# A change to a kernel

A Trainium2 kernel in raw Bass. Each change is traced through the code before it is run; then its result is given, and at the end why.

## The inputs

From the reference program:

~~~python
kernel_name = 'mk_decoder_postln_d2_seqx_r8_577a51'
~~~

The reference program's inputs, by name, type and shape:

~~~text
x: float32 [8, 256, 128]
ctx_1024: float32 [8, 512, 128]
L0_attn_ln_att_g: float32 [128]
L0_attn_ln_att_b: float32 [128]
L0_attn_ln_ffn_g: float32 [128]
L0_attn_ln_ffn_b: float32 [128]
L0_attn_att_time_decay: float32 [128]
L0_attn_att_time_first: float32 [128]
L0_attn_att_mix_k: float32 [128]
L0_attn_att_mix_v: float32 [128]
L0_attn_att_mix_r: float32 [128]
L0_attn_att_wk: float32 [128, 128]
L0_attn_att_wv: float32 [128, 128]
L0_attn_att_wr: float32 [128, 128]
L0_attn_att_wo: float32 [128, 128]
L0_attn_ffn_mix_k: float32 [128]
L0_attn_ffn_mix_r: float32 [128]
L0_attn_ffn_wk: float32 [128, 512]
L0_attn_ffn_wv: float32 [512, 128]
L0_attn_ffn_wr: float32 [128, 128]
L0_xattn_q_w: float32 [128, 128]
L0_xattn_k_w: float32 [128, 128]
L0_xattn_norm_w: float32 [128]
L0_xattn_gate_w: float32 [128, 128]
L0_xattn_gate_b: float32 [128]
L0_ffn_Wr: float32 [8, 128]
L0_ffn_W1: float32 [8, 128, 512]
L0_ffn_b1: float32 [8, 512]
L0_ffn_Wo: float32 [512, 128]
L0_ffn_bo: float32 [128]
L0_ffn_gamma: float32 [128]
L0_ffn_beta: float32 [128]
L1_attn_W_attn: float32 [128, 384]
L1_attn_b_attn: float32 [384]
L1_attn_W_proj: float32 [128, 128]
L1_attn_b_proj: float32 [128]
L1_xattn_Wq: float32 [1024, 128]
L1_xattn_bq: float32 [1024]
L1_xattn_Wk: float32 [1024, 128]
L1_xattn_bk: float32 [1024]
L1_xattn_Wv: float32 [1024, 128]
L1_xattn_bv: float32 [1024]
L1_xattn_Wo: float32 [128, 1024]
L1_ffn_Wr: float32 [128, 8]
L1_ffn_br: float32 [8]
L1_ffn_W1: float32 [8, 128, 512]
L1_ffn_b1: float32 [8, 512]
L1_ffn_W2: float32 [8, 512, 128]
L1_ffn_b2: float32 [8, 128]
~~~

## The kernel

This version passes the check below. Parts that the changes do not touch are left out, as marked.

~~~python
from contextlib import ExitStack
import concourse.bass as bass
from concourse import mybir
F32 = mybir.dt.float32
BF16 = mybir.dt.bfloat16
U32 = mybir.dt.uint32
ALU = mybir.AluOpType
ACT = mybir.ActivationFunctionType
AX = mybir.AxisListType
P = 128
D = 128
BATCH, SEQ, CTX = 8, 256, 512
GROUP = 2
ITERS = BATCH // GROUP
TOK = GROUP * SEQ
TT = TOK // P
# ... lines 17 to 21 left out
E = 8
# ... lines 23 to 30 left out
CAP = max(1, int(SEQ / E * 1.25))
SLOTS = E * CAP
# ... lines 33 to 60 left out
):
    with ExitStack() as stack:
# ... lines 63 to 76 left out
        PARTS = 3
        b1_parts = sb("b1_parts", [PARTS * E, LIN], BF16)
# ... lines 79 to 99 left out
        before = sb("before", [P, P], BF16)
# ... lines 101 to 108 left out
        iota_e = sb("iota_e", [P, PARTS * E])
        iota_ei = sb("iota_ei", [P, PARTS * E], mybir.dt.int32)
        iota_c = sb("iota_c", [P, CAP])
        iota_ci = sb("iota_ci", [P, CAP], mybir.dt.int32)
# ... lines 113 to 140 left out
        X = sb("X", [P, TT, D])
# ... lines 142 to 168 left out
        lg = sb("lg", [P, TT, E])
        top = sb("top", [P, TT, E])
        topi = sb("topi", [P, TT, E], U32)
        topf = sb("topf", [P, TT, 2])
        onehot = sb("onehot", [P, TT, PARTS * E])
        ohT = sb("ohT", [PARTS * E, TOK], BF16)
# ... lines 175 to 219 left out
        ex1 = sb("ex1", [P, TT, E])
        esum = sb("esum", [P, TT])
        einv = sb("einv", [P, TT])
        A = sb("A", [P, TT, E])
        A_bf = sb("A_bf", [P, TT, E], BF16)
        posA = sb("posA", [P, TT, E])
        disp = mix_c(TT, SLOTS)
# ... lines 227 to 229 left out
        hid = mix_c(2, HT, GROUP * CAP)
# ... lines 231 to 241 left out
        ps = stack.enter_context(nc.psum_tensor("ps", [P, 8, 512], F32))
# ... lines 243 to 279 left out
        ctxT_ps, ctxT_ready = semaphore("ctxT_ps"), semaphore("ctxT_ready")
# ... lines 281 to 288 left out
        route_ps, onehot_ready = semaphore("route_ps"), semaphore("onehot_ready")
# ... lines 290 to 302 left out
        q_ps, k_ps, vx_ps = semaphore("q_ps"), semaphore("k_ps"), semaphore("vx_ps")
        q_ready, k_ready = semaphore("q_ready"), semaphore("k_ready")
# ... lines 305 to 310 left out
        r1_ps, e1_arg, e1_exp = semaphore("r1_ps"), semaphore("e1_arg"), semaphore("e1_exp")
        two_hot, pos_ps, disp_ready = semaphore("two_hot"), semaphore("pos_ps"), semaphore("disp_ready")
# ... lines 313 to 412 left out
        def _(pe):
            def keep_awake(b, count):
                for _ in range(count):
                    pe.transpose(ps[:, b, 2 * P:3 * P], ident[:, :], ident[:, :])
# ... lines 417 to 424 left out
            def turn_x(it, n, between=0):
                for seq in range(GROUP):
                    if seq:
                        keep_awake(6, between)
                    pe.wait_ge(layer_done, it * (LAYERS * GROUP) + (n - 1) * GROUP + seq + 1)
                    turn_seq(X, XT_BANKS[n - 1][seq], seq).then_inc(xT_ps, 1)
# ... lines 431 to 461 left out
            keep_awake(5, 20)
# ... lines 463 to 523 left out
            def first_recurrent(n):
# ... lines 525 to 532 left out
                keep_awake(5, 26)
# ... lines 534 to 540 left out
                pe.wait_ge(ctxT_ready, n * 2 + 1)
                project_k(5, 0, 0)
                first_turn(2)
                pe.wait_ge(ctxT_ready, n * 2 + 2)
                project_k(5, 1, 1)
                project_v(5, 2, 0)
# ... lines 547 to 551 left out
                project_v(5, 3, 1)
                pe.wait_ge(consts_ready, 1)
            def memory(it):
                project_k(6, 1, 0)
                pe.wait_ge(rf_ready, it + 1)
                project_v(6, 7, 0)
                turn_x(it, 1)
                project_k(6, 5, 1)
                pe.wait_ge(xw_ready, it + 1)
                pe.matmul(bank(3), qk_fold[:, :], OT[:, :], start=True, stop=True).then_inc(qp_ps, 1)
                keys_read(it, 6, 0)
# ... lines 563 to 580 left out
                def turn_probs(t):
                    pe.wait_ge(lg_exp, it * TT + t + 1)
                    if t == 0:
                        keys_read(it, 6, 1)
# ... lines 585 to 589 left out
                def values(t):
                    b, tq = t // QT, t % QT
                    if t == 0:
                        values_read(it, 6, 1)
# ... lines 594 to 612 left out
                values_read(it, 6, 0)
                token_major(7, XT, gwT[:, :]).then_inc(gate_ps, 1)
                project_v(6, 6, 1)
# ... lines 616 to 626 left out
                project_k(7, 2, 0)
                project_k(7, 3, 1)
                project_v(7, 4, 0)
                project_v(7, 5, 1)
                project_k(0, 1, 0)
            def mixture_top1(it):
                turn_x(it, 2)
                keys_read(it, 7, 0)
                project_k(0, 2, 1)
                turned_x_read(it, 2, 0)
                keys_read(it, 0, 0)
                for t in range(TT):
                    if t == QT:
                        turned_x_read(it, 2, 1)
                    last = pe.matmul(ps[:, 1, t * E:(t + 1) * E], XT[:, t * P:(t + 1) * P], wr0T[:, :],
                                     start=True, stop=True)
                last.then_inc(route_ps, 1)
# ... lines 644 to 665 stand in the diff
                        values_read(it, 0, 1)
                    for h in range(HT):
                        last = pe.matmul(bank(acc[h]), w1a[:, e, h * P:(h + 1) * P], XE[:, e % 2, :],
                                         start=(e == 0), stop=(e == E - 1))
                        if e == E - 1:
                            last.then_inc(pre_ps, 1)
                    h = e - 2
                    if 0 <= h < HT:
                        if h == 0:
                            pe.wait_ge(b1_placed, 32)
                        pe.matmul(bank(acc[h]), b1_parts[:, h * P:(h + 1) * P], ohT[:, :], start=False, stop=False)
                    if e + 2 < E:
                        pick_rows(e + 2)
                pe.wait_ge(inter_ready, it * HT + HT - 1)
                for t in range(TT):
# ... lines 681 to 687 left out
                project_k(1, 3, 0)
                project_k(1, 4, 1)
                project_v(1, 5, 0)
                project_v(1, 6, 1)
                project_k(4, 7, 0)
                keys_read(it, 1, 0)
                project_k(4, 3, 1)
                keys_read(it, 1, 1)
                project_v(4, 4, 0)
                values_read(it, 1, 0)
                project_v(4, 5, 1)
            def project_q(it, j, b):
                pe.matmul(bank(b), xwT[:, 0, j, :], XT[:, :], start=True, stop=True).then_inc(q_ps, 1)
            def project_k(j, b, seq):
                pe.matmul(bank(b), xwT[:, 1, j, :], ctxT[:, seq * CTX:(seq + 1) * CTX], start=True, stop=True)\
                    .then_inc(k_ps, 1)
            def project_v(j, b, seq):
                for k in range(KT):
                    c = seq * KT + k
                    last = pe.matmul(ps[:, b, k * P:(k + 1) * P], ctxT[:, c * P:(c + 1) * P], xwT[:, 2, j, :],
                                     start=True, stop=True)
                last.then_inc(vx_ps, 1)
            def keys_read(it, j, seq):
                pe.wait_ge(k_ready, it * (2 * PAIRS) + K_ORDER.index((j, seq)) + 1)
            def values_read(it, j, seq):
                pe.wait_ge(vx_ready, it * (2 * PAIRS) + V_ORDER.index((j, seq)) + 1)
            def sparse_attention(it):
                turn_x(it, 3)
                values_read(it, 1, 1)
                project_v(3, 6, 0)
                keys_read(it, 4, 1)
# ... lines 719 to 723 left out
                values_read(it, 3, 0)
# ... lines 725 to 737 left out
                def mask_scores(u):
                    if u >= 2:
                        pe.wait_ge(s_arg, it * UNITS + u - 1)
                    for s in (2 * (u % 2), 2 * (u % 2) + 1):
                        pe.matmul(bank(s), ident_bf[:, :], causal[:, :].unsqueeze(1).to_broadcast([P, QUAD, P]),
# ... lines 743 to 811 left out
                keep_awake(5, 5)
# ... lines 813 to 834 left out
                project_v(2, 3, 1)
                project(1)
                project_k(2, 4, 1)
                project_k(3, 5, 1)
                project_v(2, 7, 0)
            def cross_attention(it, more_groups=True):
# ... lines 841 to 848 left out
                def turn_probs(j, t):
                    for h in range(2):
                        pe.wait_ge(c_exp, it * (NS * PAIRS) + j * NS + 2 * t + h + 1)
                        if h == 0:
# ... lines 853 to 857 left out
                            else:
                                keys_read(it, 3, 1)
# ... lines 860 to 933 left out
                values_read(it, 2, 0)
# ... lines 935 to 939 left out
                project_v(3, 6, 1)
                keys_read(it, 0, 1)
                scores(0, 0)
                values_read(it, 3, 1)
# ... lines 944 to 953 left out
                        if t % QT == QT - 1:
                            values(j, t // QT)
                project_out(PAIRS - 1, [1], 4)
                if more_groups:
                    pe.wait_ge(wo_added, (it + 1) * (PAIRS - 1))
                    rec_project(it + 1, 2, 7)
                keep_awake(6, 14 if more_groups else 22)
            def mixture_top2(it, more=True):
                turn_x(it, 5, between=3)
                keep_awake(6, 3)
                for t in range(TT):
                    if t % QT == 0:
                        turned_x_read(it, 5, t // QT)
                    last = pe.matmul(ps[:, 1, t * E:(t + 1) * E], XT[:, t * P:(t + 1) * P], wr1[:, :],
                                     start=True, stop=True)
# ... lines 969 to 980 stand in the diff
                    if t % QT:
                        pe.matmul(o, ones_bf[:, :], A_bf[:, t - 1, :], start=True, stop=False)
# ... lines 983 to 995 stand in the diff
                                         stop=(tq == QT - 1))
                    last.then_inc(xb_ps, 1)
                def turn_comb():
                    pe.wait_ge(comb_ready, it + 1)
                    if more:
                        pe.wait_ge(kvr_ready, (it + 1) * 3 + 3)
                    for k in range(SB):
                        for t in range(TT):
                            n = min(P, SLOTS - k * P)
# ... lines 1005 to 1010 stand in the diff
                    for h in range(HT):
                        last = pe.matmul(ps[:, e % 2, h * W:(h + 1) * W], w1b[:, e, h * P:(h + 1) * P],
                                         xb[:, :, e * CAP:(e + 1) * CAP], start=True, stop=True)
                    last.then_inc(hid_ps, 1)
                def down(e):
                    pe.wait_ge(hid_ready, it * E + e + 1)
                    if e >= 2:
                        pe.wait_ge(y_ready, it * E + e - 1)
                    for h in range(HT):
                        last = pe.matmul(ps[:, 2 + e % 2, 0:W], w2b[:, e, h, :], hid[:, e % 2, h, :],
# ... lines 1021 to 1029 stand in the diff
                        rec_attend(it + 1)
                    down(e)
                    if e == 0:
                        turn_comb()
                    if more and e == 1:
                        pe.wait_ge(combT_ready, it + 1)
                        rec_turn(it + 1, 2, 5)
                    if more and 3 <= e < 3 + HT // 2:
                        rec_widen(it + 1, 2 * (e - 3))
                        rec_widen(it + 1, 2 * (e - 3) + 1)
                    if more and e == 5:
                        rec_gate(it + 1)
                    if more and e == 6:
                        rec_narrow(it + 1, 0)
                if more:
                    rec_narrow(it + 1, 1)
                else:
                    keep_awake(0, 3)
# ... lines 1048 to 1066 left out
            def group(it, more=True):
# ... lines 1068 to 1070 left out
                cross_attention(it, more)
                mixture_top2(it, more)
            first_recurrent(0)
            for it in range(ITERS):
                group(it, more=it < ITERS - 1)
        @block.scalar
        def _(act):
# ... lines 1078 to 1099 left out
            def ctx_turned(n, b):
                for g in range(2):
                    act.wait_ge(ctxT_ps, n * 2 + g + 1)
                    copy(ctxT[:, g * 512:(g + 1) * 512], bank(b + g)).then_inc(ctxT_ready, 1)
# ... lines 1104 to 1117 left out
            def rec_receptance(n, b):
                act.wait_ge(kvr_ps, n * 3 + 3)
                act.activation(rS[:, :, :], seqs(b), ACT.Sigmoid).then_inc(kvr_ready, 1)
# ... lines 1121 to 1133 left out
            def first_recurrent(n):
# ... lines 1135 to 1144 left out
                rec_receptance(n, 4)
                set_up(1)
                act.wait_ge(wT_sb, 2)
                copy(xbv_wide, cols[:, R_XBV:R_XBV + PAIRS].unsqueeze(2).to_broadcast([P, PAIRS, P])).then_inc(cols_ready, 1)
# ... lines 1149 to 1152 left out
                for seq in range(GROUP):
                    keys(n, 5, seq, seq)
                context_values(n, 5, 2, 0)
# ... lines 1156 to 1158 left out
                context_values(n, 5, 3, 1)
            def keys(it, j, b, seq):
                act.wait_ge(k_ps, it * (2 * PAIRS) + K_ORDER.index((j, seq)) + 1)
                act.activation(keys_of(j, seq), bank(b), ACT.Identity, bias=col(R_BK + j)).then_inc(k_ready, 1)
            def context_values(it, j, b, seq):
                act.wait_ge(vx_ps, it * (2 * PAIRS) + V_ORDER.index((j, seq)) + 1)
                copy(values_of(j, seq), tiles(b)).then_inc(vx_ready, 1)
            def memory(it):
                act.activation(decay_e[:, :], col(R_DECAY), ACT.Exp)
                for seq in range(GROUP):
                    act.wait_ge(layer_done, it * (LAYERS * GROUP) + seq + 1)
                    for t in range(seq * QT, (seq + 1) * QT):
                        last = act.activation(alpha[:, t, :], X[:, t, :], ACT.Square, scale=float(D) ** -0.5,
# ... lines 1172 to 1175 left out
                keys(it, 6, 1, 0)
# ... lines 1177 to 1181 left out
                keys(it, 6, 5, 1)
                context_values(it, 6, 7, 0)
# ... lines 1184 to 1190 left out
                context_values(it, 6, 6, 1)
# ... lines 1192 to 1194 left out
                    copy(probT[:, 0, 0:n], psf[:, 4 * 512:4 * 512 + n]).then_inc(pT_ready, 1)
                    if t == 0:
                        exps(1)
                    if t + 2 < TT:
                        exps(t + 2)
                    if t == QT:
                        act.wait_ge(gate_sum, it + 1)
                        act.activation(alpha[:, :, :], alpha[:, :, :], ACT.Sigmoid).then_inc(alpha_ready, 1)
                keys(it, 7, 2, 0)
                keys(it, 7, 3, 1)
                context_values(it, 7, 4, 0)
                context_values(it, 7, 5, 1)
                keys(it, 0, 1, 0)
            def mixture_top1(it):
                x_turned(it, 2)
# ... lines 1210 to 1219 stand in the diff
                keys(it, 1, 3, 0)
                keys(it, 1, 4, 1)
                context_values(it, 1, 5, 0)
                context_values(it, 1, 6, 1)
                keys(it, 4, 7, 0)
                keys(it, 4, 3, 1)
                context_values(it, 4, 4, 0)
                context_values(it, 4, 5, 1)
            def sparse_attention(it):
                act.wait_ge(cols_ready, 6)
                x_turned(it, 3)
                context_values(it, 3, 6, 0)
                act.wait_ge(qkv_ps, it * 4 + 1)
                act.activation(qT[:, :], bank(1), ACT.Identity, bias=battq_scaled[:, 0:1], scale=float(HD) ** -0.5)\
                    .then_inc(qk_ready, 1)
# ... lines 1235 to 1276 left out
                context_values(it, 2, 3, 1)
            def cross_attention(it, more_groups=True):
# ... lines 1279 to 1312 left out
                        if t == 2 and j in (3, 4) and more_groups:
                            rec_projected(it + 1, j - 3, 7)
                        if t in (1, 2) and j in (5, 6) and more_groups:
                            rec_exp(it + 1, 2 * (j - 5) + t - 1)
                keys(it, 2, 4, 1)
                keys(it, 3, 5, 1)
                context_values(it, 2, 7, 0)
                x_turned(it, 4)
                queries(0)
                context_values(it, 3, 6, 1)
                exps(0, 0, 0)
                exps(0, 0, 1)
                for j in range(PAIRS):
                    pair(j)
                keep_context(PAIRS - 1, 1)
# ... lines 1328 to 1345 stand in the diff
                    for k in range(SB):
                        n = min(P, SLOTS - k * P)
                        last = copy(combT[0:n, k, :], ps[0:n, 5 + k, :])
                    last.then_inc(combT_ready, 1)
                def relu(e):
                    act.wait_ge(hid_ps, it * E + e + 1)
                    for h in range(HT):
                        last = act.activation(hid[:, e % 2, h, :], ps[:, e % 2, h * W:(h + 1) * W], ACT.Relu,
                                              bias=col(R_B1 + e * HT + h))
                    last.then_inc(hid_ready, 1)
                relu(0)
                for e in range(E):
                    if e + 1 < E:
                        relu(e + 1)
                    act.wait_ge(y_ps, it * E + e + 1)
                    act.activation(yT[:, :, e * CAP:(e + 1) * CAP],
# ... lines 1362 to 1365 left out
                    if more and e == 1:
                        rec_turned(it + 1, 2, 5, R_FLNG, R_FLNB)
                    if more and 3 <= e < 3 + HT // 2:
                        rec_rectify(it + 1, 2 * (e - 3))
                        rec_rectify(it + 1, 2 * (e - 3) + 1)
                    if more and e == 5:
# ... lines 1372 to 1378 left out
            def group(it, more=True):
# ... lines 1380 to 1382 left out
                cross_attention(it, more)
                mixture_top2(it, more)
# ... lines 1385 to 1387 left out
            group(ITERS - 1, more=False)
        @block.gpsimd
        def _(pool):
# ... lines 1391 to 1407 left out
            pool.iota(iota_ei[:, :], pattern=[[0, PARTS], [1, E]], base=0, channel_multiplier=0)
            pool.iota(iota_ci[:, :], pattern=[[1, CAP]], base=1, channel_multiplier=0)
            pool.drain()
            def masks():
# ... lines 1412 to 1416 left out
                for dst, src in ((ident_bf, ident), (causal, causal_f), (before, before_f), (iota_e, iota_ei),
                                 (iota_c, iota_ci)):
# ... lines 1419 to 1424 left out
            def head_constants():
                strips = head_mask[:, :].rearrange("p (s i) -> p s i", i=QUAD)
                pool.tensor_tensor(quad_mask[:, :], strips[:, 0, :], strips[:, 1, :], ALU.add)
# ... lines 1428 to 1430 left out
                pool.tensor_copy(head_ones[:, :, :], head_mask[:, :].unsqueeze(2).to_broadcast([P, NH, CB]))
                for s in range(2, STRIPS):
                    pool.drain()
                    pool.tensor_tensor(quad_mask[:, :], quad_mask[:, :], strips[:, s, :], ALU.add)
# ... lines 1435 to 1451 left out
            def rec_value_mix():
                for z, r in ((zv, R_MV), (zr, R_MR)):
                    pool.tensor_tensor(z[:, :, :], dT[:, :, :], col(r).unsqueeze(2).to_broadcast([P, GROUP, SEQ]), ALU.mult)
                    pool.drain()
                    pool.tensor_tensor(z[:, :, :], z[:, :, :], hT[:, :, 0:SEQ], ALU.add).then_inc(vr_mix_ready, 1)
# ... lines 1457 to 1468 left out
            def rec_weighted_values(n):
                pool.wait_ge(wkv_exp, n * 4 + 2)
                pool.tensor_tensor(b2v[:, :, :], ex[1][:, :, :], vS[:, :, :], ALU.mult).then_inc(b2v_ready, 1)
            def rec_own_values(n):
                pool.wait_ge(wkv_exp, n * 4 + 4)
                pool.tensor_tensor(bv_[:, :, :], ex[3][:, :, :], vS[:, :, :], ALU.mult)
            def rec_numerator(n):
                pool.wait_ge(p_ready, n + 1)
                pool.tensor_tensor(t_num[:, :, :], ex[2][:, :, :], p_num[:, :, 0:SEQ], ALU.mult)
                pool.drain()
                pool.tensor_tensor(t_num[:, :, :], t_num[:, :, :], bv_[:, :, :], ALU.add)
            def rec_numerator_gated(n):
                pool.drain()
                pool.wait_ge(kvr_ready, n * 3 + 3)
                pool.tensor_tensor(t_num[:, :, :], t_num[:, :, :], rS[:, :, :], ALU.mult).then_inc(tnum_ready, 1)
            def split_biases():
                pool.wait_ge(b1_loaded, 16)
                for part in (b1_parts[0:E, :], b1_mid[:, :]):
                    pool.tensor_copy(part, b1_rest)
                    pool.drain()
                    pool.tensor_copy(b1_part, part)
# ... lines 1490 to 1494 left out
            def group(it, more=True):
                for seq in range(GROUP):
                    pool.wait_ge(ssq_ready, it * GROUP + seq + 1)
                    r = slice(seq * QT, (seq + 1) * QT)
                    pool.tensor_tensor(ssq_eps[:, r], ssq[:, r], eps_rms[:, r], ALU.add)
# ... lines 1500 to 1504 left out
                for t in range(TT):
                    last = pool.tensor_tensor(nTok[:, t, :], NHAT[:, t, :], normw_bc[:, :], ALU.mult)
                last.then_inc(ntok_ready, 1)
                rstd_of(it, 1)
                if it == 0:
                    pool.wait_ge(onehot_ready, 1)
# ... lines 1511 to 1513 left out
                def keys_of_tile(n):
                    t = SP_ORDER[n]
                    pool.tensor_tensor(km[n % 2].rearrange("p (i k) -> p i k", i=QUAD),
                                       kT[:, t * P:(t + 1) * P].unsqueeze(1).to_broadcast([P, QUAD, P]),
                                       quad_mask[:, :].unsqueeze(2).to_broadcast([P, QUAD, P]), ALU.mult)\
                        .then_inc(km_ready, 1)
                pool.wait_ge(km_first, it + 1)
                for b in range(GROUP):
                    k0 = b * SEQ + P - CB
                    last = pool.tensor_tensor(far_keys[:, b, :].rearrange("p (h c) -> p h c", c=CB),
                                              kT[:, k0:k0 + CB].unsqueeze(1).to_broadcast([P, NH, CB]),
                                              head_mask[:, :].unsqueeze(2).to_broadcast([P, NH, CB]), ALU.mult)
# ... lines 1526 to 1529 left out
                for i in range(QUAD):
                    last = pool.tensor_tensor(VQ[i].rearrange(by_head, h=NH), V[:, :, :].rearrange(by_head, h=NH),
                                              quad_heads[:, i:i + 1, :].unsqueeze(3).to_broadcast([P, TT, NH, HD]),
                                              ALU.mult)
                last.then_inc(vq_ready, 1)
                pool.wait_ge(s_ps, it * UNITS + 2)
                keys_of_tile(2)
                pool.tensor_tensor(NHAT[:, :, :], X[:, :, :], bproj_bc[:, :].unsqueeze(1).to_broadcast([P, TT, D]),
                                   ALU.add).then_inc(base_ready, 1)
                pool.wait_ge(s_ps, it * UNITS + 4)
                keys_of_tile(3)
                rstd_of(it, 4)
                if more:
                    rec_rstd(it + 1, 1)
                    rec_token_change(it + 1)
                    rec_value_mix()
                    rec_key_differences(it + 1)
                    rec_weighted_values(it + 1)
                    rec_own_differences(it + 1)
                    rec_own_values(it + 1)
# ... lines 1550 to 1556 stand in the diff
                    rec_rstd(it + 1, 3)
                else:
                    rstd_of(it, 6)
            rec_rstd(0, 1)
            masks()
            pool.wait_ge(den_ready, 1)
            rec_numerator(0)
            rec_numerator_gated(0)
            head_constants()
            expert_rows()
            rec_rstd(0, 2)
            pool.wait_ge(wT_sb, N_SETUP)
            rec_rstd(0, 3)
            for it in range(ITERS):
                group(it, more=it < ITERS - 1)
        @block.vector
        def _(dve):
            def tiles_of(seq):
                return range(seq * QT, (seq + 1) * QT)
            def half_of(view, seq):
                return view[:, seq * QT:(seq + 1) * QT, :]
            def moments(src, seq):
                for t in tiles_of(seq):
                    dve.bn_stats(bn[:, t, 0:6], src[:, t, :])
                dve.drain()
                for t in tiles_of(seq):
                    last = dve.bn_aggr(mv[:, t, :], bn[:, t, :])
                return last
            def normalised(src, dst, seq):
                for t in tiles_of(seq):
                    last = dve.tensor_scalar(dst[:, t, :], src[:, t, :], mv[:, t, 0:1], rstd[:, t:t + 1],
                                             ALU.subtract, ALU.mult)
# ... lines 1589 to 1605 left out
            def token_shift(z, r, done):
                for b in range(GROUP):
                    last = dve.scalar_tensor_tensor(out=z[:, b, :], in0=dT[:, b, :], scalar=col(r),
                                                    in1=hT[:, b, 0:SEQ], op0=ALU.mult, op1=ALU.add)
# ... lines 1610 to 1626 left out
            def rec_running_max(n):
                dve.wait_ge(kvr_ready, n * 3 + 1)
                for b in range(GROUP):
                    last = dve.tensor_tensor_scan(o_max[:, b, 1:SEQ + 1], w_bc[:, :], kS[:, b, :], -1e38, ALU.add, ALU.max)
                last.then_inc(o_max_ready, 1)
            def rec_first_max():
                for b in range(GROUP):
                    last = dve.scalar_tensor_tensor(out=o_new[:, b, :], in0=kS[:, b, :], scalar=col(R_FIRST),
                                                    in1=o_max[:, b, 0:SEQ], op0=ALU.add, op1=ALU.max)
                last.then_inc(o_new_ready, 1)
            def rec_key_sum(n):
                dve.wait_ge(wkv_exp, n * 4 + 2)
                for b in range(GROUP):
                    dve.tensor_tensor_scan(q_den[:, b, 1:SEQ + 1], ex[0][:, b, :], ex[1][:, b, :], 0.0, ALU.mult, ALU.add)
            def rec_value_sum(n):
                dve.wait_ge(b2v_ready, n + 1)
                for b in range(GROUP):
                    last = dve.tensor_tensor_scan(p_num[:, b, 1:SEQ + 1], ex[0][:, b, :], b2v[:, b, :], 0.0,
                                                  ALU.mult, ALU.add)
                last.then_inc(p_ready, 1)
            def rec_denominator(n):
                dve.drain()
                dve.wait_ge(wkv_exp, n * 4 + 4)
                dve.tensor_tensor(t_den[:, :, :], ex[2][:, :, :], q_den[:, :, 0:SEQ], ALU.mult)
                dve.drain()
                dve.tensor_tensor(t_den[:, :, :], t_den[:, :, :], ex[3][:, :, :], ALU.add)
                dve.drain()
            def rec_inverse(b):
                dve.reciprocal(rec[:, b, :], t_den[:, b, :])
            def rec_wkv(n):
                dve.drain()
                dve.wait_ge(tnum_ready, n + 1)
                dve.tensor_tensor(rec[:, :, :], rec[:, :, :], t_num[:, :, :], ALU.mult).then_inc(wkv_ready, 1)
            def rec_second_norm(n):
                dve.wait_ge(att_ps, n + 1)
                for seq in range(GROUP):
                    dve.tensor_tensor(half_of(X1, seq), half_of(X0, seq), half_of(tiles(4), seq), ALU.add)
# ... lines 1664 to 1671 left out
            def rec_feed(n, last_use_of_x=None):
                for h in range(HT):
                    dve.wait_ge(kf_relu, n * HT + h + 1)
                    dve.tensor_tensor(big2[:, h, :], big[:, h, :], big[:, h, :], ALU.mult).then_inc(kf_ready, 1)
                dve.tensor_tensor(X1[:, :, :], X1[:, :, :], X0[:, :, :], ALU.add)
                dve.wait_ge(rf_ready, n + 1)
                for seq in range(GROUP):
                    dve.wait_ge(ffn_ps, n * GROUP + seq + 1)
                    h = half_of(rf, seq)
                    dve.tensor_tensor(h, h, half_of(tiles(5 + seq), seq), ALU.mult)
                    dve.drain()
                    dve.tensor_tensor(h, h, half_of(X1, seq), ALU.add)
                    dve.drain()
                    moments(rf, seq).then_inc(rvar_ready, 1)
                rec_normalised(n, 3, rf, X, layer_done, last_use_of_x)
            def mixed_weights(w, row, done):
                dve.tensor_scalar(own_w[w], (wk, wv, wr)[w][:, :], col(row), None, ALU.mult)
# ... lines 1689 to 1692 left out
            def first_max(b):
                return dve.tensor_tensor_scan(o_max[:, b, 1:SEQ + 1], w_bc[:, :], kS[:, b, :], -1e38, ALU.add, ALU.max)
            def first_columns():
# ... lines 1696 to 1698 left out
                dve.tensor_scalar(decay_w[:, :], decay_e[:, :], -1.0, None, ALU.mult).then_inc(cols_ready, 1)
                mixed_weights(1, R_MV, vr_mix_ready)
                dve.tensor_scalar(w_bc[:, :], w_bc[:, :], decay_w[:, 0:1], None, ALU.add).then_inc(cols_ready, 1)
                mixed_weights(2, R_MR, vr_mix_ready)
            def other_columns():
                dve.wait_ge(wT_sb, 2)
                dve.tensor_scalar(bq_scaled[:, :], cols[:, R_BQ:R_BQ + PAIRS], float(DK) ** -0.5, None, ALU.mult)\
                    .then_inc(cols_ready, 1)
                dve.tensor_scalar(battq_scaled[:, :], col(R_BATT), float(HD) ** -0.5, None, ALU.mult)\
                    .then_inc(cols_ready, 1)
            def first_recurrent(n):
# ... lines 1710 to 1722 left out
                dve.tensor_tensor(b2v[:, :, :], ex[1][:, :, :], vS[:, :, :], ALU.mult).then_inc(b2v_ready, 1)
                rec_value_sum(n)
                dve.wait_ge(wkv_exp, 4)
                dve.tensor_tensor(bv_[:, :, :], ex[3][:, :, :], vS[:, :, :], ALU.mult)
# ... lines 1727 to 1735 left out
            def memory(it):
                for seq in range(GROUP):
                    dve.wait_ge(rms_ready, it * GROUP + seq + 1)
                    for t in tiles_of(seq):
                        last = dve.tensor_scalar(NHAT[:, t, :], X[:, t, :], rms_inv[:, t:t + 1], None, ALU.mult)
                    last.then_inc(nhat_ready, 1)
                dve.tensor_scalar(lg_scale[:, :], rms_inv[:, :], float(D) ** -0.5, None, ALU.mult)
# ... lines 1743 to 1746 left out
                for t in range(TT):
                    n, lo = CTX + (t % QT + 1) * P, 2 * (t % 2) * 512
                    dve.wait_ge(lg_ps, it * TT + t + 1)
                    dve.tensor_reduce(lg_nmax[:, t:t + 1], psf[:, lo:lo + n], AX.X, ALU.max, negate=True)
                    dve.drain()
                    dve.tensor_tensor(nmax[:, t:t + 1], lg_nmax[:, t:t + 1], lg_scale[:, t:t + 1], ALU.mult)\
                        .then_inc(lg_max, 1)
                    if t == 1:
                        dve.wait_ge(gate_ps, it + 1)
                        dve.tensor_tensor(alpha[:, :, :], tiles(7), gate_bc[:, :].unsqueeze(1).to_broadcast([P, TT, D]),
                                          ALU.add).then_inc(gate_sum, 1)
                dve.wait_ge(lg_exp, it * TT + TT)
                dve.reciprocal(rinv[:, 0:TT], rsum[:, 0, 0:TT])
                dve.drain()
                dve.wait_ge(out_stored, it * 16 + 1)
                def gated(seq):
                    y = half_of(Y, seq)
                    dve.wait_ge(av_ps, it * GROUP + seq + 1)
                    for t in tiles_of(seq):
                        dve.scalar_tensor_tensor(out=Y[:, t, :], in0=ps[:, 6 + seq, t * D:(t + 1) * D],
                                                 scalar=rinv[:, t:t + 1], in1=X[:, t, :], op0=ALU.mult,
# ... lines 1768 to 1773 left out
                    dve.wait_ge(alpha_ready, it + 1)
                    dve.tensor_tensor(y, y, half_of(alpha, seq), ALU.mult)
                    dve.drain()
                    dve.scalar_tensor_tensor(out=y, in0=half_of(X, seq), scalar=2.0, in1=y, op0=ALU.mult, op1=ALU.add)
                    dve.drain()
                layer_norm(it, 1, gated, Y, X, layer_done)
            def mixture_top1(it):
                dve.wait_ge(route_ps, it + 1)
                dve.tensor_copy(lg[:, :, :], ps[:, 1, 0:TT * E].rearrange("p (t e) -> p t e", t=TT))
                dve.drain()
                for t in range(TT):
                    dve.max(top[:, t, :], lg[:, t, :])
                dve.drain()
                for t in range(TT):
                    dve.max_index(topi[:, t, :], top[:, t, :], lg[:, t, :])
# ... lines 1789 to 1797 stand in the diff
                    dve.tensor_tensor(XE[:, e % 2, :], XT[:, :], bank(3 + e % 2), ALU.mult).then_inc(xe_ready, 1)
                for t in range(TT):
                    dve.tensor_tensor(NHAT[:, t, :], X[:, t, :], bo_bc[:, :], ALU.add)
                    dve.tensor_tensor(X1[:, t, :], X[:, t, :], beta_bc[:, :], ALU.add)
                dve.memset(bn_eps, 1e-12 * D)
                dve.drain()
                for seq in range(GROUP):
                    dve.wait_ge(moe_ps, it * GROUP + seq + 1)
                    dve.tensor_tensor(half_of(Y, seq), half_of(NHAT, seq), half_of(tiles(1 + seq), seq), ALU.add)
                    dve.drain()
                    moments(Y, seq).then_inc(var_ready, 1)
                    dve.drain()
                    for t in tiles_of(seq):
                        dve.scalar_tensor_tensor(out=Y[:, t, :], in0=Y[:, t, :], scalar=mv[:, t, 0:1],
                                                 in1=gamma_bc[:, :], op0=ALU.subtract, op1=ALU.mult)
                dve.memset(bn_eps, 1e-5 * D)
                dve.drain()
                def post_normalised(seq):
                    dve.wait_ge(rstd_ready, it * (LNS * GROUP) + GROUP + seq + 1)
                    for t in tiles_of(seq):
                        dve.scalar_tensor_tensor(out=Y[:, t, :], in0=Y[:, t, :], scalar=rstd[:, t:t + 1],
                                                 in1=X1[:, t, :], op0=ALU.mult, op1=ALU.add)
                    dve.drain()
                layer_norm(it, 3, post_normalised, Y, X, layer_done)
            def sparse_attention(it):
                def unit(u):
# ... lines 1824 to 1828 left out
                    dve.tensor_reduce(nm, scored, AX.X, ALU.max, negate=True)
# ... lines 1830 to 1835 left out
                    dve.tensor_tensor(SP_[u % 2], scored, nm.unsqueeze(2).to_broadcast([P, 2 * QUAD, P]), ALU.add)\
                        .then_inc(s_arg, 1)
                def far(n):
                    b = SP_ORDER[n] // QT
                    by_key = "p (h c) -> p h c"
                    dve.tensor_tensor(G[:, b, :].rearrange(by_key, c=CB), far_scores[:, b, :].rearrange(by_key, c=CB),
                                      s_nmax[:, n, :].unsqueeze(2).to_broadcast([P, NH, CB]), ALU.add).then_inc(g_arg, 1)
                def divided(n):
# ... lines 1844 to 1846 left out
                    dve.reciprocal(kT[:, r], ps[:, o, P:2 * P])
                    dve.drain()
                    dve.tensor_tensor(qT[:, r], ps[:, o, 0:P], kT[:, r], ALU.mult).then_inc(oT_ready, 1)
                def add_attention(seq):
                    dve.wait_ge(proj_ps, it * GROUP + seq + 1)
                    dve.tensor_tensor(half_of(Y, seq), half_of(NHAT, seq), half_of(tiles(1 + seq), seq), ALU.add)
                    dve.drain()
                    moments(Y, seq).then_inc(var_ready, 1)
                def attended(seq):
                    dve.wait_ge(rstd_ready, it * (LNS * GROUP) + 3 * GROUP + seq + 1)
                    normalised(Y, X, seq).then_inc(layer_done, 1)
                dve.wait_ge(xT_ready, (it * LAYERS + 3) * GROUP)
                for b in range(GROUP):
                    last = dve.tensor_copy(XTg[:, b, :, :], XT[:, b * SEQ + P - CB:b * SEQ + P].unsqueeze(1)
                                           .to_broadcast([P, NH, CB]))
# ... lines 1862 to 1864 left out
                for i in range(QUAD):
                    last = dve.tensor_scalar(km[0][:, i * P:(i + 1) * P], kT[:, t * P:(t + 1) * P], quad_mask[:, i:i + 1],
                                             None, ALU.mult)
                last.then_inc(km_first, 1)
                dve.wait_ge(qkv_ps, it * 4 + 4)
                dve.tensor_tensor(V[:, :, :], tiles(7), bv_bc[:, :].unsqueeze(1).to_broadcast([P, TT, D]), ALU.add)
                dve.tensor_tensor(Vgb.rearrange("p b h d -> p b (h d)"),
                                  ps[:, 6, 0:GROUP * D].rearrange("p (b d) -> p b d", b=GROUP),
                                  bv_bc[:, :].unsqueeze(1).to_broadcast([P, GROUP, D]), ALU.add).then_inc(v_ready, 1)
                for u in range(UNITS):
                    unit(u)
                    if u == 0:
                        dve.tensor_tensor(Vg.rearrange("p b (h d) -> p b h d", h=NH), Vgb,
                                          head_mask[:, :].unsqueeze(2).unsqueeze(1).to_broadcast([P, GROUP, NH, HD]),
                                          ALU.mult)
                        dve.wait_ge(far_ready, it + 1)
                        dve.tensor_reduce(far_nmax[:, :, :], far_scores.rearrange("p b (h c) -> p b h c", c=CB), AX.X,
# ... lines 1882 to 1892 left out
            def cross_attention(it, more_groups=True):
                def row_max(j, s):
                    dve.wait_ge(c_ps, it * (NS * PAIRS) + j * NS + s + 1)
                    dve.tensor_reduce(nmax[:, s:s + 1], bank(s % 4), AX.X, ALU.max, negate=True)\
# ... lines 1897 to 1900 left out
                def add_products(j, h, tiles_, b):
                    for t in tiles_:
                        last = dve.scalar_tensor_tensor(out=X1[:, t, :], in0=ps[:, b, t * D:(t + 1) * D],
                                                        scalar=cross_inv[:, j % 2, 2 * t + h:2 * t + h + 1], in1=X1[:, t, :],
                                                        op0=ALU.mult, op1=ALU.add)
                    return last
                def add_early(j, h, b):
                    if h == 0:
                        dve.wait_ge(wo_ps, it * (PAIRS + 2) + j + 1)
                    for t in tiles_of(0):
                        o = (h * QT + t % QT) * D
                        dve.scalar_tensor_tensor(out=X1[:, t, :], in0=ps[:, b, o:o + D],
                                                 scalar=cross_inv[:, j % 2, 2 * t + h:2 * t + h + 1], in1=X1[:, t, :],
                                                 op0=ALU.mult, op1=ALU.add)
# ... lines 1915 to 1941 left out
                def pair(j):
# ... lines 1943 to 1954 left out
                    if last_pair:
                        add_early(j - 1, 1, 7)
                        dve.wait_ge(wo_ps, it * (PAIRS + 2) + j + 1)
                        add_products(j - 1, 0, tiles_of(1), 0)
# ... lines 1959 to 1962 left out
                    if last_pair:
                        dve.drain()
                        add_products(j - 1, 1, tiles_of(1), 1).then_inc(wo_added, 1)
# ... lines 1966 to 1968 left out
                    dve.reciprocal(cross_inv[:, j % 2, :], rsum[:, j % 2, :])
                    dve.drain()
                dve.drain()
                dve.tensor_tensor(X1[:, :, :], X[:, :, :], xbv_out[:, :].unsqueeze(1).to_broadcast([P, TT, D]), ALU.add)
# ... lines 1973 to 1976 left out
                def add_last(seq):
                    dve.wait_ge(wo_ps, it * (PAIRS + 2) + PAIRS + 1 + seq)
                    for h in range(2):
                        add_products(PAIRS - 1, h, tiles_of(seq), 2 + 2 * seq + h)
                        dve.drain()
                for seq in range(GROUP):
                    add_last(seq)
                    moments(X1, seq).then_inc(var_ready, 1)
                for seq in range(GROUP):
                    dve.wait_ge(rstd_ready, it * (LNS * GROUP) + 4 * GROUP + seq + 1)
                    normalised(X1, X, seq).then_inc(layer_done, 1)
            def mixture_top2(it, more=True):
                if more:
                    rec_denominator(it + 1)
                dve.wait_ge(r1_ps, it + 1)
                dve.tensor_tensor(lg[:, :, :], ps[:, 1, 0:TT * E].rearrange("p (t e) -> p t e", t=TT),
                                  br_bc[:, :].unsqueeze(1).to_broadcast([P, TT, E]), ALU.add)
                dve.drain()
# ... lines 1995 to 2020 stand in the diff
                dve.drain()
                def slots(m, t):
# ... lines 2023 to 2032 stand in the diff
                        last = dve.tensor_tensor(slots(comb, t), slots(disp, t), per_expert(ex1, t), ALU.mult)
                    last.then_inc(comb_ready, 1)
                def add_mixture(seq):
                    dve.wait_ge(comb_ps, it * GROUP + seq + 1)
                    dve.tensor_tensor(half_of(Y, seq), half_of(X, seq), half_of(tiles(4 - seq), seq), ALU.add)
                    dve.drain()
                if more:
                    for b in range(GROUP):
                        rec_inverse(b)
                    rec_wkv(it + 1)
                    combined()
                    rec_second_norm(it + 1)
                    rec_feed_mix(it + 1)
                    rec_feed(it + 1, add_mixture)
                else:
                    combined()
                if more:
# ... lines 2050 to 2053 left out
            def group(it, more=True):
# ... lines 2055 to 2057 left out
                cross_attention(it, more)
                mixture_top2(it, more)
# ... lines 2060 to 2063 left out
            for it in range(ITERS):
                group(it, more=it < ITERS - 1)
# ... lines 2066 to 2091 left out
~~~

## The check

Each version is built for the chip and then run in the instruction-level simulator with its race detector on. The run must end, and the outputs must be finite and agree with the reference within bounds. A version can fail by a data race, a semaphore race, a deadlock, NaN or inf, wrong values, a read of memory that it has not written, or a refusal by the build. The simulator fills memory that was never written with NaN and refuses most reads of bytes that still belong to an earlier tile. The race detector takes semaphore waits and drains, with what follows from them, as order. Queue order serves between TensorE's matmuls and transposes, except in the row-tile case below; on another engine it does not order a compute instruction's write after an earlier compute instruction's read, whatever the distance. It also counts as data races, when nothing orders them, two engines on one PSUM bank and 32-partition quadrant, reads included; two matmuls from different row tiles of one tiling mode into one bank and quadrant; and two Pool instructions in which different Q7 cores both read or both write the same 16 partitions, the cores being counted from each operand's start partition. A wait on an engine's compute instruction covers its earlier compute instructions. Most reads of SBUF or PSUM bytes last written under another tensor's name are refused, padding included.

## Change 1, to the kernel above

~~~diff
--- before.py
+++ after.py
@@ -644,22 +644,22 @@
                 values_read(it, 7, 1)
                 project_v(0, 5, 0)
                 project_v(0, 6, 1)
-                project_k(2, 7, 0)
                 keys_read(it, 0, 1)
                 pe.wait_ge(onehot_ready, it + 1)
                 for t in range(TT):
                     last = pe.transpose(ps[0:PARTS * E, 2, t * P:(t + 1) * P], onehot[:, t, :], ident[:, :])
                 last.then_inc(ohT_ps, 1)
+                project_k(2, 7, 0)
                 def pick_rows(e):
                     pe.matmul(bank(3 + e % 2), pick[:, e, :], ohT[0:E, :], start=True, stop=True)\
                         .then_inc(pick_ps, 1)
                 acc = (5, 6, 7, 0)
                 pe.wait_ge(layers_loaded, 16 * len(layer_loads))
-                project_k(3, 4, 0)
                 pe.wait_ge(ohT_ready, it + 1)
                 pick_rows(0)
-                keys_read(it, 3, 0)
                 pick_rows(1)
+                project_k(3, 1, 0)
+                keys_read(it, 2, 0)
                 for e in range(E):
                     pe.wait_ge(xe_ready, it * E + e + 1)
                     if e == 0:
@@ -969,12 +969,10 @@
                 last.then_inc(r1_ps, 1)
                 if more:
                     turn_ctx(it + 1, 5)
-                    keep_awake(4, 4)
-                    for seq in range(GROUP):
-                        pe.wait_ge(ctxT_ready, (it + 1) * 2 + seq + 1)
-                        project_k(5, 3 + seq, seq)
+                    pe.wait_ge(ctxT_ready, (it + 1) * 2 + 1)
+                    project_k(5, 3, 0)
                 else:
-                    keep_awake(6, 32)
+                    keep_awake(6, 22)
                 pe.wait_ge(two_hot, it + 1)
                 for t in range(TT):
                     o = ps[:, 2, t * E:(t + 1) * E]
@@ -983,13 +981,15 @@
                     last = pe.matmul(o, before[:, :], A_bf[:, t, :], start=(t % QT == 0), stop=True)
                 last.then_inc(pos_ps, 1)
                 if more:
-                    for seq in range(GROUP):
-                        project_v(5, seq, seq)
-                    keys_read(it + 1, 5, 1)
+                    pe.wait_ge(ctxT_ready, (it + 1) * 2 + 2)
+                    project_k(5, 4, 1)
+                    project_v(5, 0, 0)
                 else:
-                    keep_awake(6, 18)
-                pe.wait_ge(disp_ready, it + 1)
+                    keep_awake(6, 12)
                 for b in range(GROUP):
+                    if more:
+                        keys_read(it + 1, 5, b)
+                    pe.wait_ge(disp_ready, it * GROUP + b + 1)
                     for tq in range(QT):
                         t = b * QT + tq
                         last = pe.matmul(ps[:, 3 + b, 0:SLOTS], X[:, t, :], disp[:, t, :], start=(tq == 0),
@@ -1005,6 +1005,8 @@
                             last = pe.transpose(ps[0:n, 5 + k, t * P:(t + 1) * P], comb[:, t, k * P:k * P + n],
                                                 ident[:, :])
                     last.then_inc(combT_ps, 1)
+                if more:
+                    project_v(5, 1, 1)
                 pe.wait_ge(xb_ready, it * GROUP + GROUP)
                 W = GROUP * CAP
                 def up(e):
@@ -1021,9 +1023,11 @@
                                          start=(h == 0), stop=(h == HT - 1))
                     last.then_inc(y_ps, 1)
                 if more:
-                    values_read(it + 1, 5, 1)
+                    values_read(it + 1, 5, 0)
                 up(0)
                 for e in range(E):
+                    if more and e == 0:
+                        values_read(it + 1, 5, 1)
                     if e + 1 < E:
                         up(e + 1)
                     if more and e == 0:
@@ -1210,10 +1214,10 @@
                 keys(it, 0, 2, 1)
                 context_values(it, 0, 5, 0)
                 context_values(it, 0, 6, 1)
-                keys(it, 2, 7, 0)
                 act.wait_ge(ohT_ps, it + 1)
                 copy(ohT[:, :], ps[0:PARTS * E, 2, :]).then_inc(ohT_ready, 1)
-                keys(it, 3, 4, 0)
+                keys(it, 2, 7, 0)
+                keys(it, 3, 1, 0)
                 for h, b in enumerate((5, 6, 7, 0)):
                     act.wait_ge(pre_ps, it * HT + h + 1)
                     act.activation(big[:, h, :], bank(b), ACT.Gelu).then_inc(inter_ready, 1)
@@ -1328,18 +1332,19 @@
             def mixture_top2(it, more=True):
                 x_turned(it, 5)
                 if more:
-                    rec_receptance(it + 1, 7)
                     ctx_turned(it + 1, 5)
+                    keys(it + 1, 5, 3, 0)
                 act.wait_ge(e1_arg, it + 1)
                 act.activation(ex1[:, :, :], ex1[:, :, :], ACT.Exp).then_inc(e1_exp, 1)
                 if more:
-                    for seq in range(GROUP):
-                        keys(it + 1, 5, 3 + seq, seq)
-                    for seq in range(GROUP):
-                        context_values(it + 1, 5, seq, seq)
+                    rec_receptance(it + 1, 7)
+                    keys(it + 1, 5, 4, 1)
+                    context_values(it + 1, 5, 0, 0)
                 for b in range(GROUP):
                     act.wait_ge(xb_ps, it * GROUP + b + 1)
                     copy(xb[:, b, :], ps[:, 3 + b, 0:SLOTS]).then_inc(xb_ready, 1)
+                if more:
+                    context_values(it + 1, 5, 1, 1)
                 W = GROUP * CAP
                 def comb_turned():
                     act.wait_ge(combT_ps, it + 1)
@@ -1550,7 +1555,7 @@
                     rec_numerator(it + 1)
                 rstd_of(it, 5)
                 if more:
-                    pool.wait_ge(disp_ready, it + 1)
+                    pool.wait_ge(disp_ready, it * GROUP + GROUP)
                     rec_numerator_gated(it + 1)
                     rec_rstd(it + 1, 2)
                 if more:
@@ -1789,9 +1794,8 @@
                 dve.drain()
                 dve.tensor_copy(topf[:, :, 0:1], topi[:, :, 0:1])
                 dve.drain()
-                for t in range(TT):
-                    last = dve.tensor_scalar(onehot[:, t, :], iota_e[:, :], topf[:, t, 0:1], None, ALU.is_equal)
-                last.then_inc(onehot_ready, 1)
+                dve.tensor_tensor(onehot[:, :, :], iota_e[:, :].unsqueeze(1).to_broadcast([P, TT, PARTS * E]),
+                                  topf[:, :, 0:1].to_broadcast([P, TT, PARTS * E]), ALU.is_equal).then_inc(onehot_ready, 1)
                 dve.wait_ge(xT_ready, (it * LAYERS + 2) * GROUP)
                 for e in range(E):
                     dve.wait_ge(pick_ps, it * E + e + 1)
@@ -1995,26 +1999,20 @@
                 for t in range(TT):
                     dve.max(top[:, t, :], lg[:, t, :])
                 dve.drain()
+                for t in range(TT):
+                    dve.max_index(topi[:, t, :], top[:, t, :], lg[:, t, :])
+                dve.drain()
+                dve.tensor_copy(topf[:, :, :], topi[:, :, 0:2])
+                dve.drain()
+                for part, which in ((A[:, :, :], 0), (onehot[:, :, 0:E], 1)):
+                    dve.tensor_tensor(part, iota_e[:, 0:E].unsqueeze(1).to_broadcast([P, TT, E]),
+                                      topf[:, :, which:which + 1].to_broadcast([P, TT, E]), ALU.is_equal)
+                dve.drain()
+                dve.tensor_tensor(A[:, :, :], A[:, :, :], onehot[:, :, 0:E], ALU.add)
+                dve.drain()
+                dve.tensor_copy(A_bf[:, :, :], A[:, :, :]).then_inc(two_hot, 1)
                 dve.tensor_tensor(ex1[:, :, :], lg[:, :, :], top[:, :, 0:1].to_broadcast([P, TT, E]), ALU.subtract)\
                     .then_inc(e1_arg, 1)
-                for t in range(TT):
-                    dve.max_index(topi[:, t, :], top[:, t, :], lg[:, t, :])
-                dve.drain()
-                dve.tensor_copy(topf[:, :, :], topi[:, :, 0:2])
-                dve.drain()
-                for t in range(TT):
-                    dve.tensor_scalar(A[:, t, :], iota_e[:, 0:E], topf[:, t, 0:1], None, ALU.is_equal)
-                    dve.tensor_scalar(onehot[:, t, 0:E], iota_e[:, 0:E], topf[:, t, 1:2], None, ALU.is_equal)
-                dve.drain()
-                dve.tensor_tensor(A[:, :, :], A[:, :, :], onehot[:, :, 0:E], ALU.add)
-                dve.drain()
-                dve.tensor_copy(A_bf[:, :, :], A[:, :, :]).then_inc(two_hot, 1)
-                dve.wait_ge(e1_exp, it + 1)
-                dve.tensor_reduce(esum[:, :], ex1[:, :, :], AX.X, ALU.add)
-                dve.drain()
-                dve.reciprocal(einv[:, :], esum[:, :])
-                dve.drain()
-                dve.tensor_tensor(ex1[:, :, :], ex1[:, :, :], einv[:, :].unsqueeze(2).to_broadcast([P, TT, E]), ALU.mult)
                 dve.wait_ge(pos_ps, it + 1)
                 dve.scalar_tensor_tensor(out=posA[:, :, :], in0=ps[:, 2, 0:TT * E].rearrange("p (t e) -> p t e", t=TT),
                                          scalar=1.0, in1=A[:, :, :], op0=ALU.add, op1=ALU.mult)
@@ -2023,10 +2021,17 @@
                     return m[:, t, :].rearrange("p (e c) -> p e c", e=E)
                 def per_expert(m, t):
                     return m[:, t, :].unsqueeze(2).to_broadcast([P, E, CAP])
-                for t in range(TT):
-                    last = dve.tensor_tensor(slots(disp, t), iota_c[:, :].unsqueeze(1).to_broadcast([P, E, CAP]),
-                                             per_expert(posA, t), ALU.is_equal)
-                last.then_inc(disp_ready, 1)
+                for seq in range(GROUP):
+                    for t in tiles_of(seq):
+                        last = dve.tensor_tensor(slots(disp, t), iota_c[:, :].unsqueeze(1).to_broadcast([P, E, CAP]),
+                                                 per_expert(posA, t), ALU.is_equal)
+                    last.then_inc(disp_ready, 1)
+                dve.wait_ge(e1_exp, it + 1)
+                dve.tensor_reduce(esum[:, :], ex1[:, :, :], AX.X, ALU.add)
+                dve.drain()
+                dve.reciprocal(einv[:, :], esum[:, :])
+                dve.drain()
+                dve.tensor_tensor(ex1[:, :, :], ex1[:, :, :], einv[:, :].unsqueeze(2).to_broadcast([P, TT, E]), ALU.mult)
                 dve.drain()
                 def combined():
                     for t in range(TT):
~~~

### Trace

1. Hunks in order.
 - PE top1: `project_k(2,7,0)` moves after the onehot transposes. `project_k(3,4,0)` becomes `project_k(3,1,0)`, after both picks. `keys_read(it,3,0)` becomes `keys_read(it,2,0)`, before the expert loop. Banks 7, 4, 1.
 - PE top2, routing: `keep_awake(4,4)` goes; only `project_k(5,3,0)` precedes `two_hot`; last-group keep_awake counts shrink.
 - PE top2, after positions: ctxT wait, `project_k(5,4,1)`, `project_v(5,0,0)`; per-b `keys_read`; `disp_ready` counted per sequence.
 - PE: `project_v(5,1,1)` after the xb matmuls; `values_read` split around `up(0)` and `up(1)`.
 - ACT top1: ohT copy ahead of keys 2 and 3; keys 3 from bank 1.
 - ACT top2: keys(5,0) first, receptance after Exp, values(5,1) after the xb copies.
 - Pool: `disp_ready` threshold.
 - DVE top1: one broadcast `tensor_tensor` for `onehot`.
 - DVE top2: two-hot before e1_arg, broadcast compares, disp signalled twice, softmax sum after disp.

2. Key order in top1. PE now produces (0,1), (2,0), (3,0); ACT's `keys(it, 2, 7, 0)` then `keys(it, 3, 1, 0)` follow the same order, as did the old text. The K_ORDER list is left out, but the relative order is unchanged, so every count keeps its meaning.

3. Bank 7: can the accumulator `acc[2]` overwrite keys still being read? At e=0 the matmuls into banks 5, 6, 7, 0 start after `keys_read(it, 2, 0)`, reached only when ACT has evacuated bank 7. Banks 5 and 6 keep `values_read(it, 0, 1)`, and bank 0 had `keys_read(it, 0, 0)` earlier. Closed.

4. Bank 1 before its new use: the router logits are there, read by DVE's `tensor_copy(lg...)`. PE passed `wait_ge(onehot_ready, it + 1)`, whose increment is on a later DVE instruction, so that read is done. After its use: the mixture output goes to banks 1 and 2 (`tiles(1 + seq)`), and no keys_read for (3,0) stands before it. PE waits there for `inter_ready` at it*4+4 (`it * HT + HT - 1` is one less: it waits for the third Gelu if HT = 4). Even the first Gelu of this group follows `keys(it, 3, 1, 0)` on ACT, and a wait on an engine's compute instruction covers its earlier compute ones. Threshold it*4+3 needs three Gelus of this group, so bank 1 is free.

5. Bank 4 for `pick_rows(1)`: it no longer carries keys. Its former content was values (7,0), covered by `values_read(it, 7, 1)` at the top of the hunk. Bank 3 held keys (7,1), which precede (0,0) in production, and `keys_read(it, 0, 0)` covers it. Bank 2 for the transposes held keys (0,1), and `keys_read(it, 0, 1)` still stands before them.

6. Top1 cycle? PE: transposes, project_k(2), wait ohT_ready. ACT: ohT_ps, copy, ohT_ready, keys 2, keys 3. PE: picks, project_k(3), `keys_read(2,0)`. ACT needs only k_ps for (2,0), already issued. No loop.

7. The `onehot` operand shapes: iota_e [P,24] broadcast over 4 tiles, and topf column 0 broadcast over 24. All are fp32 SBUF at partition 0, two tensor inputs, which VectorE allows. Column 1 of topf is not read here. topf is drained before use. The overwrite of the previous group's onehot follows PE's reads through ohT_ps, ohT_ready, pick_ps, which DVE waited on. Values equal the former per-tile compare.

8. Top2 DVE. max_index, drain, topf, drain, then A and onehot[:, :, 0:E], drain, add, drain, A_bf with two_hot. The subtract into ex1 comes next and reads lg and top, both drained. Writing ex1 after last group's `combined` reads is separated by many drains. A_bf's earlier PE readers were covered by last group's `pos_ps` wait. The reduce stands behind `wait_ge(e1_exp, it + 1)`, and each of sum, reciprocal and product is drained, with a final drain before `combined`. posA is drained by the context line before `slots`, so disp reads settled data.

9. disp_ready: two increments per group. PE waits it*2+1 then it*2+2; b=0 reads tiles 0 and 1, exactly what the first increment covers; b=1 reads 2 and 3. Pool waits it*2+2. At it=0: 1, 2 and 2; at it=2: 5, 6 and 6; at it=3 Pool skips since `more` is false, PE uses 7, 8. One engine increments, in order. Could DVE's writing of tiles 2 and 3 meet PE's read of 0 and 1? Different bytes.

10. PE top2 keys and banks. `project_k(5,3,0)` waits ctxT_ready at (it+1)*2+1, which covers columns 0 to 511, sequence 0. Bank 3 was last read by DVE's `add_last`, ordered by layer_done in `turn_x(it, 5)`. Bank 4 likewise. `project_k(5,4,1)` follows the +2 wait. `project_v(5,0,0)` reads sequence 0 only. Before the xb matmul into bank 3+b comes `keys_read(it + 1, 5, b)`: bank 3 for (5,0), bank 4 for (5,1). Each is evacuated first.

11. `project_v(5,1,1)` is at the body's indentation, outside `turn_comb`, so it is issued once, before the xb_ready wait. Its bank 1 held router logits read by DVE before two_hot, on which PE waited. Then `values_read(5,0)` guards bank 0 for `up(0)`, and `values_read(5,1)` at e=0 stands before `up(1)` into bank 1. Order of V on PE and ACT: (5,0) then (5,1) both.

12. Banks 5, 6, 7 in `turn_comb`: SLOTS is 320, so three chunks. Banks 5 and 6 hold ctx turns, freed by the +2 ctxT wait PE passed. Bank 7 holds receptance, now read later by ACT; is it still protected? `pe.wait_ge(kvr_ready, (it + 1) * 3 + 3)` stands in turn_comb. Printed PE lines between put nothing in bank 7: 6 for keep_awake, 5 and 6 for the ctx turns, 3, 4, 0, 1, 2 otherwise. Where turn_x puts its tiles is left out, but ACT's `x_turned` preceded the receptance read before as well.

13. Cycle test in top2 with `more`. ACT: ctx turns, keys(5,0) needing PE's project_k, which needs only ctxT +1. Then e1_arg from DVE, which depends on r1_ps, issued before. Then Exp, receptance (kvr_ps already issued), keys(5,1) and values(5,0), which PE issues after two_hot and ctxT +2. DVE needs pos_ps, which PE issues after two_hot; then disp; then e1_exp, already reachable. Pool needs disp then kvr_ready, and DVE's `rec_wkv` needs tnum after both. ACT's xb copies need disp, and `context_values(5,1,1)` matches PE's issue just after. PE's xb_ready wait does not depend on it. No loop. With `more` false two_hot, pos_ps, disp, e1 and xb remain, and they run in order.

14. SBUF destinations: keys_of and values_of for j=5 are written after k_ps or vx_ps from matmuls that follow all of this group's cross-attention on PE. rS is written later than before; its Pool reader waits kvr_ready, and that reader's previous read precedes through tnum and wkv.

15. Correction to step 4: the threshold is it*HT + HT - 1, not the full count, and step 4's closure rests on that smaller value; it still suffices because keys 3 precede every Gelu of the group.

16. No fault found. The riskiest new access is `project_k(3, 1, 0)` in bank 1 without its own keys_read, closed by the `inter_ready` wait through ACT's order; next is receptance's delayed read of bank 7, closed by kvr_ready in `turn_comb`. Left-out lines leave a small doubt. The forecast is that the check is met.

Verdict before the run: it passes the check (chance of passing: 93 in 100).

### Result

The version passed the check. It also gave the right result on a Trainium2 chip.

## Why change 1 passed

A near version failed with a data race:

~~~text
PsumBankConflict: PSUM bank conflict (core 0): PE WRITE(ps) and the earlier Activation READ(ps) both use PSUM bank 7, partitions 0-31, and nothing orders them: the earlier instruction is Activation instruction #86 and engine PE is only synchronized with Activation instructions through #85.
Prior Instruction I-8083 : ACT Activation wait:S[k_ps]>=R[Activation_tmp_8080] out=[dt.float32@rf_set:[[512, 128], [1, 512]]] in=[dt.float32@ps_set+3584:[[4096, 128], [1, 512]], dt.float32@cols_set+24:[[78, 128], [1, 1]], 1, 0] func=ActivationFunctionType.Identity  update:S[k_ready]++1
[cut]
~~~

From that version to this one:

~~~diff
--- before.py
+++ after.py
@@ -660,4 +660,5 @@
                 pick_rows(1)
                 project_k(3, 1, 0)
+                keys_read(it, 2, 0)
                 for e in range(E):
                     pe.wait_ge(xe_ready, it * E + e + 1)
~~~

The easiest place to break is PSUM bank 7 in the top-1 mixture. `project_k(2, 7, 0)` fills it, ACT's `keys(it, 2, 7, 0)` reads it out, and at e=0 the matmul for h=2 writes it, since `acc = (5, 6, 7, 0)`. The moved code lets ACT copy `ohT` first, so `pe.wait_ge(ohT_ready, it + 1)` covers ACT only up to that copy. `xe_ready` comes from DVE and brings no later ACT order. The added `keys_read(it, 2, 0)` before the expert loop supplies it.

The near version lacks that line. Its message names ACT reading `ps_set+3584`, and 7 × 512 = 3584, with `k_ps` waited and `k_ready` updated: a keys read of bank 7. PE is synchronized only through #85, likely the `ohT` copy, and the read is #86. The PE write is likely the h=2 matmul at e=0; the message does not print it.

In the old kernel `keys_read(it, 3, 0)` stood before `pick_rows(1)`, and key 3 followed key 2 on ACT, so it covered bank 7 as well. The deciding rule is from the check and message: two engines on one bank and quadrant need an order. The Trainium skill's PSUM page states the same collision as a hardware error.

The trace in hindsight. The forecast was right. Step 3 decided it, closing bank 7 by `keys_read(it, 2, 0)`, which the near version confirms. Step 3 is false in "bank 0 had `keys_read(it, 0, 0)` earlier": those keys are in bank 1, from `project_k(0, 1, 0)`. Step 4 is false in "`inter_ready` at it*4+4": the threshold is it*4+3, as its own parenthesis and step 15 say, and it still suffices. Step 12 rests partly on left-out lines for `turn_x` banks; the pass settles that doubt for the simulator, and the chip gave the right result. Step 16 ranks bank 1 as riskiest; the near run shows bank 7 failing when its one line goes.

To carry over. When a PSUM evacuation is moved after the instruction whose semaphore a later writer waits on, check that the writer of that bank still has a wait that covers the evacuation itself.
